# A change to a kernel

A Trainium2 kernel in raw Bass for eight cores. Each change is traced through the code before it is run; then its result is given, and at the end why.

## The inputs

From the reference program:

~~~python
kernel_name = 'mk_sandwich_d1_jaxref_4096_87aedc'
def setup_inputs(seed: int = 0):
    np.random.seed(seed)
    _w = jnp.asarray
    def _L0_attn_setup():
        import jax, jax.numpy as jnp
        import numpy as np
        BLOCK_H = 32
        BLOCK_W = 32
        N_FEAT = 4096
        K_FEAT = 4096
        key = jax.random.key(seed)
        k1, k2, k3 = jax.random.split(key, 3)
        data = jax.random.normal(k1, (4, 1024, K_FEAT), dtype=jnp.float32)
        weight = jax.random.normal(k2, (N_FEAT, K_FEAT), dtype=jnp.float32) * 0.02
        nb, kb = (N_FEAT // BLOCK_H, K_FEAT // BLOCK_W)
        block_pattern = jax.random.randint(k3, (nb, kb), 0, 2, dtype=jnp.int32)
        mask = jnp.repeat(jnp.repeat(block_pattern, BLOCK_H, axis=0), BLOCK_W, axis=1)
        return {'data': data, 'weight': weight, 'mask': mask}
    _L0_attn_in = _L0_attn_setup()
    def _L0_ffn_setup():
        import jax, jax.numpy as jnp
        import numpy as np
        N_EXPERTS = 28
        TOP_K = 2
        RANK = 8
        LORA_ALPHA = 16
        SCALING = LORA_ALPHA / RANK
        TEMP = 1.0
        key = jax.random.key(seed)
        ks = jax.random.split(key, 5)
        B, S, D_IN, D_OUT = (4, 2048, 4096, 4096)
        x = jax.random.normal(ks[0], (B, S, D_IN), dtype=jnp.float32)
        base_W = jax.random.normal(ks[1], (D_OUT, D_IN), dtype=jnp.float32) * (1.0 / np.sqrt(D_IN))
        gate_W = jax.random.normal(ks[2], (N_EXPERTS, D_IN), dtype=jnp.float32) * (1.0 / np.sqrt(D_IN))
        lora_A = jax.random.normal(ks[3], (N_EXPERTS, RANK, D_IN), dtype=jnp.float32) * (1.0 / np.sqrt(D_IN))
        lora_B = jax.random.normal(ks[4], (N_EXPERTS, D_OUT, RANK), dtype=jnp.float32) * 0.01
        return {'x': x, 'base_W': base_W, 'gate_W': gate_W, 'lora_A': lora_A, 'lora_B': lora_B}
    _L0_ffn_in = _L0_ffn_setup()
    _d = {
        "L0_attn_data": _L0_attn_in["data"],
        "L0_attn_weight": _L0_attn_in["weight"],
        "L0_attn_mask": _L0_attn_in["mask"],
        "L0_ffn_base_W": _L0_ffn_in["base_W"],
        "L0_ffn_gate_W": _L0_ffn_in["gate_W"],
        "L0_ffn_lora_A": _L0_ffn_in["lora_A"],
        "L0_ffn_lora_B": _L0_ffn_in["lora_B"],
    }
    _x0 = _d["L0_attn_data"]
    _d["L0_attn_data"] = jax.random.normal(jax.random.fold_in(jax.random.key(seed), 1), (1, 16384, 4096), dtype=_x0.dtype)
    del _x0
    return _d
~~~

## The kernel

This version passes the check below. Parts that the changes do not touch are left out, as marked.

~~~python
import numpy as np
import ml_dtypes
import concourse.bass as bass
import concourse.mybir as mybir
from concourse.bass_utils import run_bass_kernel_spmd
F32 = mybir.dt.float32
BF16 = mybir.dt.bfloat16
I32 = mybir.dt.int32
AF = mybir.ActivationFunctionType
ALU = mybir.AluOpType
AX = mybir.AxisListType
NEG_BIG = -1e30
EPS = 1e-5
RSQRT_SEED = 1597463007.0
D = 4096
T = 2048
NT = 16
KC = 32
SW = 512
NW = 256
# ... lines 21 to 23 left out
AGW = ER + NE
SCALING = 2.0
SLOT = 16 * SW
G0 = list(range(0, 8))
# ... lines 28 to 33 stand in the diff
        self.nw = nw
        self.col = col
        self.pieces = pieces
        self.tiles = tiles
# ... lines 38 to 49 stand in the diff
    for w, tiles in [(w, G0) for w in range(7)] + [(7, ALL)] + [
# ... lines 51 to 61 left out
JA, AG_ITEM, JB = jobs()
LAST_ITEM = JB[-2].pieces[1][0]
# ... lines 64 to 76 stand in the diff
            ages = {w: max(i for i in range(item) if slot_of[i] == w) for w in range(3)}
# ... lines 78 to 80 left out
    for item, where in enumerate(slot_of):
        same = [i for i in range(item) if slot_of[i] == where]
        out.append((where, same[-1] if same else None, len(same)))
# ... lines 84 to 116 stand in the diff
                yield "th", None, [t]
# ... lines 118 to 121 left out
    for job in JB[:8]:
        for sub in job.subs[:2]:
# ... lines 124 to 131 left out
    for sub in JB[7].subs[2:]:
        yield "tg", None, sub
        yield "b", JB[7], sub
    for job in JB[8:-2]:
        for sub in job.subs:
            yield "b", job, sub
    for job in JB[-2:]:
# ... lines 139 to 141 left out
        for job in JB[-2:]:
            yield "b", job, [t]
def narrow(job):
    return job.nw == NW
def direct(job):
    return job in JB[-2:]
class Count:
    def __init__(self):
        self.unit_free = []
# ... lines 151 to 155 left out
        self.rows_done = {}
# ... lines 157 to 163 stand in the diff
                self.rows_done[kind, tiles[0]] = ev
# ... lines 165 to 174 left out
            else:
                for t in tiles:
                    ev += 1
# ... lines 178 to 185 stand in the diff
                    self.mm_of[kind, job.n0, t] = m
                if tiles[-1] == job.tiles[-1]:
                    if len(job.pieces) == 2:
                        first += 1
                        self.item_free[job.pieces[0][0]] = ("ra", first)
# ... lines 191 to 201 stand in the diff
    ag = agf.reshape(KC, 128, AGW).transpose(1, 0, 2)
    lbf = np.zeros((256, D), dtype=f)
    lbf[:ER] = loraB.transpose(0, 2, 1).reshape(ER, D)
# ... lines 205 to 212 stand in the diff
                lb=c(lb, dtype=f).reshape(8, 128, 2 * SW),
                id=idm)
def build(nc, io):
    x_ap, xp_ap, y_ap = io["x"], io["xp"], io["y"]
    wtn, wtw, mk, bw = io["wtn"], io["wtw"], io["mk"], io["bw"]
    ag, lb, id_ap = io["ag"], io["lb"], io["id"]
    stg = {"a": nc.dram_tensor("stga", [NT, 128, D], BF16).ap(),
           "b": nc.dram_tensor("stgb", [NT, 128, D], BF16).ap()}
# ... lines 221 to 223 left out
    sb = lambda name, shape, dt: st_.enter_context(nc.sbuf_tensor(name, shape, dt))
    sem = lambda name: st_.enter_context(nc.semaphore(name))
# ... lines 226 to 255 stand in the diff
        return sst[:, off[name] + i:off[name] + i + n]
    def G(name, i=0, n=1):
        return gx[:, goff[name] + i:goff[name] + i + n]
    def slot(t):
        return xT[:, t * D:(t + 1) * D]
    def lhsT(t, k):
        return xT[:, t * D + k * 128:t * D + (k + 1) * 128]
    def slot3(t):
        return slot(t).rearrange("p (k z) -> p k z", k=KC, z=128)
    def wslot(item, n=SLOT):
        where = PLACE[item][0]
        if where == LAST_SLOT:
            return xT[:, 6 * D:8 * D]
# ... lines 269 to 287 stand in the diff
        b = n % NXR
        return misc[:, b * 2048:(b + 1) * 2048].bitcast(F32)
# ... lines 290 to 295 stand in the diff
    def lbt(j):
# ... lines 297 to 309 left out
    OUT = out_buffers()
    def fo(n):
# ... lines 312 to 321 stand in the diff
    s_x1w = pair("s_x1w"); c_tg = sem("c_tg")
    s_z = [sem(f"s_z{i}") for i in range(3)]
    s_fx = [sem(f"s_fx{i}") for i in range(3)]
    s_out = [sem(f"s_out{i}") for i in range(4)]
# ... lines 326 to 336 stand in the diff
            eng.wait_ge(free_sem[what], n)
# ... lines 338 to 342 left out
    NPIECE = 64
    with nc.Block() as block:
        @block.gpsimd
# ... lines 346 to 356 stand in the diff
                    g.wait_ge(c_mm, CNT.mm_of["b", JB[7].n0, G0[-1]])
                elif before is not None:
                    what, n = CNT.item_free[before]
                    g.wait_ge(free_sem[what], n)
# ... lines 361 to 371 stand in the diff
                    g.wait_ge(c_mm, CNT.jobs_out["b", before.n0,
                                                 before.tiles[-1]])
                else:
                    g.wait_ge(c_mr, NPIECE)
                g.dma_start(lbt(j), lb[JB[j].n0 // SW]).then_inc(s_lb[j % 2], 16)
            def b_piece(j, h):
                item = JB[j].pieces[h][0]
                weights(item, wslot(item), bw[JB[j].n0 // SW][h])
            def b_job(j):
# ... lines 381 to 416 stand in the diff
                a_piece(JA[j], 1)
# ... lines 418 to 431 left out
            b_piece(n - 1, 1)
# ... lines 433 to 449 stand in the diff
            def load_xr(t, c):
                n = t * 4 + c
# ... lines 452 to 457 stand in the diff
                                         c * 1024:(c + 1) * 1024]
# ... lines 459 to 502 left out
        def _(pe):
# ... lines 504 to 506 left out
            def bank(n):
                return ps[n % BANKS]
            def piece_ready(kind, item):
# ... lines 510 to 512 left out
                if kind == "a":
                    pe.wait_ge(c_wm, item + 1)
                else:
                    where, _, uses = PLACE[item]
                    pe.wait_ge(s_w[where], 16 * (uses + 1))
            def token_ready(kind, t):
# ... lines 519 to 525 stand in the diff
                for i, t in enumerate(tiles):
                    z8 = (t % 8) * 256
                    for c in range(2):
                        z = (c * 4 + i) * 128
                        ins = pe.transpose(
                            bank(n)[:].bitcast(BF16)[:, z:z + 128],
# ... lines 532 to 565 stand in the diff
                elif kind == "h":
# ... lines 567 to 575 left out
                    ins.then_inc(c_hs, 1)
                    u += 1
                else:
# ... lines 579 to 581 left out
                    for h, (item, k0, k1) in enumerate(job.pieces):
# ... lines 583 to 588 left out
                        for i, t in enumerate(tiles):
# ... lines 590 to 599 left out
                            if last and low:
                                wait_use(pe, s_lb, j)
                                if ("g", t) not in seen:
                                    seen.add(("g", t))
                                    pe.wait_ge(c_ev, CNT.rows_done["tg", t])
# ... lines 605 to 610 left out
                            if last:
                                ins.then_inc(c_mm, 1)
# ... lines 613 to 633 stand in the diff
                sc.wait_ge(c_ev, CNT.sub_done["b", t])
                for q in range(2):
                    n = 2 * t + q
                    b, uses = OUT[n]
                    if uses:
                        sc.wait_ge(s_out[b], 16 * uses)
# ... lines 640 to 648 stand in the diff
                if kind == "tg":
                    tg += 1
                    sc.wait_ge(c_tg, tg)
                    z = (tiles[0] % 8) * 128
                    sc.activation(
# ... lines 654 to 656 left out
                            "p (k z) -> p k z", k=2, z=512),
# ... lines 658 to 667 stand in the diff
                        sc.activation(slot(t)[:, q * 1024:(q + 1) * 1024],
                                      ps[u % BANKS][:].bitcast(BF16), AF.Copy
# ... lines 670 to 678 stand in the diff
                        sc.wait_ge(c_d, t // 4 + 1)
                        sc.activation(G("e", 0, 4), G("d", 0, 4), AF.Exp
                                      ).then_inc(c_e, 1)
                    u += 1
# ... lines 683 to 689 stand in the diff
                        if direct(job):
# ... lines 691 to 699 stand in the diff
                        sc.activation(p, p, AF.Square,
                                      accum_out=qcol[:, col:col + 1]
                                      ).then_inc(c_ev, 1)
                        ev += 1
                        u += 1
                        if direct(job):
# ... lines 706 to 708 left out
                                final(t - 1)
# ... lines 710 to 729 stand in the diff
            def vf(ins):
                ins.then_inc(c_v, 1)
                nv["n"] += 1
            def vw():
                v.wait_ge(c_v, nv["n"])
            def rsqrt(out, n):
                vw()
                vf(v.tensor_scalar(S("hv", 0, n), S("v1", 0, n), -0.5, None,
                                   ALU.mult))
                vf(v.tensor_scalar(out.bitcast(I32), S("v1", 0, n).bitcast(I32),
                                   -0.5, RSQRT_SEED, ALU.mult, ALU.add))
                for _ in range(3):
                    vw()
                    vf(v.tensor_tensor(S("t4", 0, n), out, out, ALU.mult))
                    vw()
                    vf(v.tensor_tensor(S("t4", 0, n), S("t4", 0, n),
                                       S("hv", 0, n), ALU.mult))
                    vw()
                    vf(v.scalar_tensor_tensor(out, S("t4", 0, n), 1.5, out,
# ... lines 749 to 758 stand in the diff
                                    AX.X, ALU.add).then_inc(c_mr, 1)
                v.wait_ge(c_mr, q0 + n)
                vf(v.tensor_scalar(bm[:, 2 * q0:2 * (q0 + n)],
                                   msum[:, 2 * q0:2 * (q0 + n)], 0.0, None,
                                   ALU.is_gt))
            def masked(job, h):
                item, k0, k1 = job.pieces[h]
                w3 = wslot(item).rearrange("p (k n) -> p k n", k=k1 - k0,
                                           n=job.nw)
# ... lines 768 to 775 stand in the diff
                        c = job.n0 // 32 + b
                        ins = v.tensor_scalar(w3[:, p0:p1, b * 32:(b + 1) * 32],
# ... lines 778 to 793 stand in the diff
                def cols(a):
                    return a[:, t0 * NCA:(t0 + n) * NCA].rearrange(
                        "p (t c) -> p t c", t=n, c=NCA)[:, :, 0:nc_]
                vf(v.tensor_reduce(S("asum", 0, n), cols(acol), AX.X, ALU.add))
                vf(v.tensor_reduce(S("qsum", 0, n), cols(qcol), AX.X, ALU.add))
                vw()
                vf(v.tensor_scalar(S("mu", 0, n), S("asum", 0, n), 1.0 / D,
                                   None, ALU.mult))
                vw()
                vf(v.tensor_tensor(S("t4", 0, n), S("mu", 0, n),
                                   S("mu", 0, n), ALU.mult))
                vw()
                vf(v.scalar_tensor_tensor(S("v1", 0, n), S("qsum", 0, n),
                                          1.0 / D, S("t4", 0, n), ALU.mult,
# ... lines 808 to 816 stand in the diff
                                              S("t4", 0, n), ALU.max, ALU.add))
                else:
                    vf(v.tensor_scalar(S("v1", 0, n), S("v1", 0, n), 0.0, EPS,
                                       ALU.max, ALU.add))
                rsqrt(S(rname, t0, n), n)
                vw()
                vf(v.scalar_tensor_tensor(S(mname, t0, n), S("mu", 0, n), -1.0,
                                          S(rname, t0, n), ALU.mult, ALU.mult))
                vw()
                return n
            def between(t):
# ... lines 828 to 831 left out
                for c in range(4):
# ... lines 833 to 838 left out
                    v.scalar_tensor_tensor(yc, yc, S("rA", t), xr(n), ALU.mult,
                                           ALU.add).then_inc(c_x1, 1)
# ... lines 841 to 847 left out
                vf(v.tensor_scalar(S("v1"), S("mv", 2 * (t % 2) + 1), EPS, None,
                                   ALU.add))
                rsqrt(S("r1", t % 2), 1)
                vw()
            def rows(t):
                wait_use(v, s_x1w, t)
# ... lines 854 to 868 stand in the diff
                    lg = S("lg", i * NE, NE)
                    v.wait_ge(c_hs, t + 1)
# ... lines 871 to 950 left out
            def last(t):
                v.wait_ge(s_fx[t % 3], 16 * (t // 3 + 1))
                for q in range(2):
                    n = 2 * t + q
                    v.wait_ge(c_fa, n - 15)
                    v.tensor_tensor(fo(n), fo(n),
                                    fx(t)[:, 2048 * q:2048 * (q + 1)],
# ... lines 958 to 1012 stand in the diff
# ... lines 1013 to 1029 left out
def kernel(L0_attn_data, L0_attn_weight, L0_attn_mask, L0_ffn_base_W,
           L0_ffn_gate_W, L0_ffn_lora_A, L0_ffn_lora_B):
    n_cores = 8
# ... lines 1033 to 1039 stand in the diff
        np.asarray(L0_ffn_base_W, dtype=np.float32),
        np.asarray(L0_ffn_gate_W, dtype=np.float32),
        np.asarray(L0_ffn_lora_A, dtype=np.float32),
        np.asarray(L0_ffn_lora_B, dtype=np.float32))
# ... lines 1044 to 1046 left out
    io["x"] = nc.dram_tensor("x", [T, D], F32, kind="ExternalInput").ap()
    io["xp"] = nc.dram_tensor("xp", [T, D], F32, kind="ExternalInput").ap()
    io["y"] = nc.dram_tensor("y", [T, D], F32, kind="ExternalOutput").ap()
    for nm, dt_ in (("wtn", F32), ("wtw", F32), ("mk", I32), ("bw", F32),
                    ("ag", F32), ("lb", F32), ("id", BF16)):
        io[nm] = nc.dram_tensor(nm, list(host[nm].shape), dt_,
# ... lines 1053 to 1063 left out
~~~

## The check

Each version is built for the chip and then run in the instruction-level simulator with its race detector on. The run must end, and the outputs must be finite and agree with the reference within bounds. A version can fail by a data race, a semaphore race, a deadlock, NaN or inf, wrong values, a read of memory that it has not written, or a refusal by the build. The simulator fills memory that was never written with NaN and refuses most reads of bytes that still belong to an earlier tile.

## Change 1, to the kernel above

~~~diff
--- before.py
+++ after.py
@@ -28,6 +28,7 @@
 G1 = list(range(8, 16))
 ALL = G0 + G1
 BANKS = 8
+NARROW = 4
 class Job:
     def __init__(self, n0, nw, col, pieces, tiles, sub=4):
         self.n0 = n0
@@ -38,12 +39,12 @@
         self.subs = [tiles[i:i + sub] for i in range(0, len(tiles), sub)]
 def jobs():
     a, b, n = [], [], 0
-    for j in range(2):
+    for j in range(NARROW):
         a.append(Job(j * NW, NW, j, [(n, 0, 32)], ALL))
         n += 1
-    for w, tiles in ((1, ALL), (2, ALL), (3, ALL), (4, G0), (5, G0), (6, G0),
+    for w, tiles in ((2, ALL), (3, ALL), (4, G0), (5, G0), (6, G0),
                      (7, ALL), (6, G1), (5, G1), (4, G1)):
-        a.append(Job(w * SW, SW, w + 1, [(n, 0, 16), (n + 1, 16, 32)], tiles))
+        a.append(Job(w * SW, SW, w + 2, [(n, 0, 16), (n + 1, 16, 32)], tiles))
         n += 2
     ag = [n]
     n += 1
@@ -64,13 +65,11 @@
 MISC_SLOT = 3
 LAST_SLOT = 4
 def places():
-    last_misc = JA[7].pieces[1][0]
+    last_misc = JA[8].pieces[1][0]
     slot_of = []
     for item in range(LAST_ITEM):
-        if item < 2:
-            slot_of.append(item)
-        elif item < last_misc:
-            slot_of.append([MISC_SLOT, 2, 0, 1][(item - 2) % 4])
+        if item < last_misc:
+            slot_of.append([0, 1, 2, MISC_SLOT][item % 4])
         elif item == last_misc:
             slot_of.append(MISC_SLOT)
         else:
@@ -84,33 +83,32 @@
     return out, last_misc
 PLACE, LAST_MISC = places()
 PACE = {2: (7, 11), 3: (7, 15), 4: (6, 11), 5: (6, 15), 6: (5, 11), 7: (5, 15)}
-NCA = 9
+NCA = 10
 NCB = 8
-WARM_TO = 5
-WARM = 16
-SHARED = 7
-AHEAD = 8
-BACKLOG = {7: [0, 1, 2, 3], 9: [4, 5, 6, 7], 11: [8, 9], 13: [10, 11],
-           15: [12, 13, 14, 15]}
+FIRST = """s0 0.0 s1 s2 1.0 s3 2.0 3.0 0.1 1.1 2.1 s4 3.1 s5 4.0 s6 4.1 s7 5.0
+5.1 6.0 6.1 7.0 7.1 0.2 1.2 2.2 s8 3.2 4.2 s9 5.2 s10 6.2 7.2 s11 8.0 8.1 s12
+9.0 9.1 s13 10.0 10.1 s14 11.0 11.1 s15 12.0 8.2 13.0 9.2 14.0 10.2 15.0 12.1
+13.1 14.1 15.1 11.2 12.2 13.2 14.2 15.2""".split()
 BEHIND = ({2: [0], 3: [1], 4: [2], 5: [3, 4], 6: [5], 7: [6, 7]},
           {3: [8], 4: [9], 5: [10], 6: [11, 12], 7: [13], 8: [14], 9: [15]})
 def steps():
-    done = 1
-    yield "tp", None, [0]
-    for t in range(NT):
-        while done < NT and done <= t + (1 if t < 4 else 2):
-            yield "tp", None, [done]
-            done += 1
-        yield "a", JA[0], [t]
-        for e in BACKLOG.get(t, []):
-            yield "a", JA[1], [e]
-    for job in JA[2:8]:
-        for sub in job.subs:
+    for word in FIRST:
+        if word[0] == "s":
+            yield "sm", None, [int(word[1:])]
+        else:
+            t, c = word.split(".")
+            yield "a", JA[int(c)], [int(t)]
+    for sub in JA[3].subs:
+        yield "a", JA[3], sub
+    for job in JA[4:9]:
+        for i, sub in enumerate(job.subs):
             yield "a", job, sub
-    for sub in JA[8].subs[:2]:
-        yield "a", JA[8], sub
+            if job in JA[4:6] and i % 2:
+                yield "vs", None, [4 * (2 * JA.index(job) - 8 + i // 2)]
+    for sub in JA[9].subs[:2]:
+        yield "a", JA[9], sub
     n = 0
-    for job in JA[8:]:
+    for job in JA[9:]:
         for sub in job.subs[-2:]:
             yield "a", job, sub
             for t in BEHIND[0].get(n, []):
@@ -157,7 +155,11 @@
         self.mm_of = {}
         ev = hu = m = first = st = 0
         for kind, job, tiles in steps():
-            if kind in ("tp", "th"):
+            if kind == "sm":
+                self.unit_free.append(("r0", tiles[0] + 1))
+            elif kind == "vs":
+                self.unit_free.append(("v0", tiles[0] // 4 + 1))
+            elif kind == "th":
                 for _ in range(4):
                     ev += 1
                     self.unit_free.append(("ev", ev))
@@ -178,8 +180,7 @@
                     m += 1
                     self.unit_free.append(("ev", ev))
                     self.out_of[kind, job.n0, t] = ev
-                    if not narrow(job) or m % 2:
-                        st += 1
+                    st += 1
                     if not direct(job):
                         self.store_of[kind, t] = st - 1
                     self.sub_done[kind, t] = ev
@@ -191,11 +192,22 @@
                     self.item_free[job.pieces[-1][0]] = ("mm", m)
                     self.jobs_out[kind, job.n0, tiles[-1]] = m
 CNT = Count()
+def units_of(what):
+    out, n = {}, 0
+    for kind, job, tiles in steps():
+        if kind == what:
+            out[tiles[0]] = n
+        n += (4 if kind == "th" else
+              1 if kind in ("tg", "sm", "vs") else len(tiles))
+    return out
+SUM_UNIT = units_of("sm")
+VAR_UNIT = units_of("vs")
 def host_layouts(W, mask, baseW, gateW, loraA, loraB):
     f = np.float32
     wp = W.reshape(8, SW, 128, 32).transpose(0, 2, 3, 1)
-    wtn = np.stack([wp[0][:, :, j * NW:(j + 1) * NW] for j in range(2)])
-    wtw = wp[1:].reshape(7, 128, 2, 16, SW).transpose(0, 2, 1, 3, 4)
+    wtn = np.stack([wp[j // 2][:, :, j % 2 * NW:(j % 2 + 1) * NW]
+                    for j in range(NARROW)])
+    wtw = wp[2:].reshape(6, 128, 2, 16, SW).transpose(0, 2, 1, 3, 4)
     mk = mask.reshape(8, 16, 32, 128, 32).transpose(0, 3, 1, 2, 4)
     bw = baseW.reshape(8, SW, 2, 16, 128).transpose(0, 2, 4, 3, 1)
     agf = np.concatenate([loraA.reshape(ER, D).T, gateW.T], axis=1)
@@ -205,8 +217,8 @@
     lb = lbf.reshape(2, 128, 8, SW).transpose(2, 1, 0, 3)
     idm = np.asarray(np.eye(128).astype(ml_dtypes.bfloat16))
     c = np.ascontiguousarray
-    return dict(wtn=c(wtn, dtype=f).reshape(2, 128, 32 * NW),
-                wtw=c(wtw, dtype=f).reshape(7, 2, 128, 16 * SW),
+    return dict(wtn=c(wtn, dtype=f).reshape(NARROW, 128, 32 * NW),
+                wtw=c(wtw, dtype=f).reshape(6, 2, 128, 16 * SW),
                 mk=c(mk, dtype=np.int32).reshape(8, 128, 16 * 1024),
                 bw=c(bw, dtype=f).reshape(8, 2, 128, 16 * SW),
                 ag=c(ag, dtype=f).reshape(128, KC * AGW),
@@ -226,30 +238,33 @@
     pair = lambda n: [sem(n + "0"), sem(n + "1")]
     xT = sb("xT", [128, NT * D], BF16)
     ring = sb("ring", [128, 3 * SLOT], BF16)
-    misc = sb("misc", [128, 12288], BF16)
+    misc = sb("misc", [128, 16384], BF16)
     evs = sb("evs", [128, 2 * 1024], BF16)
-    reg = sb("reg", [128, 4096], BF16)
+    reg = misc[:, 12288:16384]
+    ones = sb("ones", [128, 128], BF16)
+    sqp = sb("sqp", [128, 4 * 128], F32)
+    sqt = sb("sqt", [128, 128], F32)
     ident = sb("ident", [128, 128], BF16)
     acol = sb("acol", [128, NT * NCA], F32)
     qcol = sb("qcol", [128, NT * NCA], F32)
     bm = sb("bm", [128, 128], F32)
     msum = sb("msum", [128, 128], F32)
     bst = sb("bst", [128, 48], F32)
-    sst = sb("sst", [128, 600], F32)
+    sst = sb("sst", [128, 560], F32)
     ps = [st_.enter_context(nc.psum_tensor(f"ps{i}", [128, 512], F32))
           for i in range(BANKS)]
     off = {}
     cur = 0
-    for name, n in (("mv", 4), ("v1", 4), ("hv", 4), ("t4", 4), ("mv0", 2 * NT),
-                    ("nm0", NT), ("asum", 4), ("qsum", 4), ("mu", 4),
+    for name, n in (("mv", 4), ("v1", 4), ("hv", 4), ("t4", 4), ("v0", NT),
+                    ("one", 1), ("asum", 4), ("qsum", 4), ("mu", 4),
                     ("rA", NT), ("mrA", NT), ("r1", 2), ("fr", 1), ("rB", NT),
                     ("mrB", NT), ("lg", 4 * NE), ("m8", 32), ("i1", 8),
                     ("i2", 8), ("z1", NE), ("z2", NE), ("k1", 4 * NE),
                     ("k2", 4 * NE)):
         off[name] = cur
         cur += n
-    assert cur <= 600
-    gx = sb("gx", [128, 64], F32)
+    assert cur <= 560
+    gx = sb("gx", [128, 36], F32)
     goff = {"d": 0, "e": 4, "o": 8, "p1": 12, "p2": 16, "t": 20, "c1": 24,
             "c2": 28, "t3": 32}
     def S(name, i=0, n=1):
@@ -269,19 +284,16 @@
         if where == MISC_SLOT:
             return misc[:, 0:n]
         return ring[:, where * SLOT:where * SLOT + n]
-    XSET = [0, 1, 2] * 4 + [0, 1, 0, 1]
+    XSET = [0, 1, 2, 3, 0, 1, 2, 3, 0, 1, 2, 4, 0, 2, 4, 0]
     def xprev(t):
         same = [e for e in range(t) if XSET[e] == XSET[t]]
         return same[-1] if same else None
     def xuse(t):
         return sum(XSET[e] == XSET[t] for e in range(t))
-    LAST_IN_MISC = max(t for t in range(NT) if XSET[t] == 0)
-    LAST_IN_RING = max(t for t in range(NT) if XSET[t] == 1)
-    assert LAST_IN_MISC == 14 and LAST_IN_RING == 15
     def xf(t):
-        return (misc[:, 0:8192], ring[:, 2 * SLOT:3 * SLOT], xT[:, 12 * D:14 * D])[XSET[t]].bitcast(F32)
-    def xn(t):
-        return (misc[:, 8192:12288], slot(15), slot(14))[XSET[t]]
+        return (misc[:, 0:8192], xT[:, 12 * D:14 * D], xT[:, 14 * D:16 * D],
+                ring[:, 2 * SLOT:3 * SLOT], misc[:, 8192:16384])[XSET[t]].bitcast(F32)
+    sqb = misc[:, 8192:12288].bitcast(F32)
     NXR = 5
     hfb = misc[:, 10240:12288]
     def xr(n):
@@ -290,6 +302,8 @@
     def mpiece(q):
         if q < 8:
             return xT[:, 8 * D + q * 2048:8 * D + (q + 1) * 2048]
+        if q < 16:
+            return misc[:, 8192 + (q % 4) * 2048:8192 + (q % 4 + 1) * 2048]
         return reg[:, (q % 2) * 2048:(q % 2 + 1) * 2048]
     def hbt(g):
         return reg[:, 0:2048] if g == 0 else misc[:, 0:2048]
@@ -312,10 +326,11 @@
         b = OUT[n][0]
         z = misc[:, 2048 + 4096 * b:2048 + 4096 * (b + 1)] if b < 2 else slot(n // 2)
         return z.bitcast(F32)
-    s_w = [sem(f"s_w{i}") for i in range(5)]; s_wa = sem("s_wa")
+    s_w = [sem(f"s_w{i}") for i in range(5)]
+    s_na = [sem(f"s_na{i}") for i in range(NARROW)]
     s_m = pair("s_m"); s_lb = pair("s_lb")
-    s_x = [sem(f"s_x{i}") for i in range(3)]
-    s_me = [sem(f"s_me{i}") for i in range(8)]
+    s_x = [sem(f"s_x{i}") for i in range(5)]
+    s_me = [sem(f"s_me{i}") for i in range(16)]
     s_st = [sem(f"s_st{i}") for i in range(4)]; s_id = sem("s_id")
     s_y = [sem(f"s_y{i}") for i in range(2)]
     s_xr = [sem(f"s_xr{i}") for i in range(NXR)]
@@ -326,11 +341,13 @@
     c_fr = sem("c_fr"); c_fa = sem("c_fa")
     c_tp = sem("c_tp"); c_mm = sem("c_mm"); c_hs = sem("c_hs")
     c_ra = sem("c_ra"); c_ev = sem("c_ev"); c_hu = sem("c_hu")
-    c_xn = sem("c_xn"); c_xq = sem("c_xq"); c_r0 = sem("c_r0"); c_mr = sem("c_mr")
+    c_xc = sem("c_xc"); c_sm = sem("c_sm"); c_r0 = sem("c_r0"); c_mr = sem("c_mr")
+    c_on = sem("c_on"); c_sq = sem("c_sq"); c_sr = sem("c_sr"); c_vs = sem("c_vs")
+    c_v0 = sem("c_v0")
     c_wm = sem("c_wm"); c_v = sem("c_v"); c_x1 = sem("c_x1")
     c_h = sem("c_h"); c_d = sem("c_d")
     c_e = sem("c_e"); c_y = sem("c_y")
-    free_sem = {"ev": c_ev, "hu": c_hu, "hs": c_hs, "ra": c_ra, "mm": c_mm}
+    free_sem = {"r0": c_r0, "v0": c_v0, "ev": c_ev, "hu": c_hu, "hs": c_hs, "ra": c_ra, "mm": c_mm}
     def wait_bank(eng, u):
         if u >= BANKS:
             what, n = CNT.unit_free[u - BANKS]
@@ -346,11 +363,32 @@
         def _(g):
             def mask_of(q0, n):
                 for q in range(q0, q0 + n):
-                    if q >= 10:
-                        g.wait_ge(c_mr, q - 1)
+                    if q == 12:
+                        g.wait_ge(c_r0, max(t for t in range(NT) if XSET[t] == 4) + 1)
+                    if q >= 16:
+                        g.wait_ge(c_mr, max(q - 1, 16))
                     g.dma_start(mpiece(q), mk[q // 8][:, (q % 8) * 2048:
                                                       (q % 8 + 1) * 2048]
-                                ).then_inc(s_me[q] if q < 8 else s_m[q % 2], 16)
+                                ).then_inc(s_me[q] if q < 16 else s_m[q % 2], 16)
+            def token_rows(t):
+                if xprev(t) is not None:
+                    g.wait_ge(c_r0, xprev(t) + 1)
+                elif XSET[t] == 4:
+                    g.wait_ge(c_mr, 12)
+                g.dma_start(xf(t), xp_ap[t * 128:(t + 1) * 128, :]
+                            ).then_inc(s_x[XSET[t]], 16)
+            def columns(c):
+                item = JA[c].pieces[0][0]
+                where, _, uses = PLACE[item]
+                w = wslot(item)
+                if c == 2:
+                    g.wait_ge(c_r0, max(t for t in range(NT) if XSET[t] == 3) + 1)
+                if c == 3:
+                    g.wait_ge(c_r0, max(t for t in range(NT) if XSET[t] == 0) + 1)
+                g.dma_start(w[:, 0:SLOT // 2], wtn[c][:, 0:SLOT // 2]
+                            ).then_inc(s_na[c], 16)
+                g.dma_start(w[:, SLOT // 2:SLOT], wtn[c][:, SLOT // 2:SLOT]
+                            ).then_inc(s_w[where], 16)
             def weights(item, dst, src):
                 where, before, _ = PLACE[item]
                 if item == LAST_ITEM:
@@ -361,11 +399,7 @@
                 g.dma_start(dst, src).then_inc(s_w[where], 16)
             def a_piece(job, h):
                 item = job.pieces[h][0]
-                if job.nw == NW:
-                    src = wtn[job.n0 // NW]
-                else:
-                    src = wtw[job.n0 // SW - 1][h]
-                weights(item, wslot(item), src)
+                weights(item, wslot(item), wtw[job.n0 // SW - 2][h])
             def low_rank(j):
                 if j >= 2:
                     before = JB[j - 2]
@@ -381,36 +415,28 @@
                 low_rank(j)
                 b_piece(j, 0)
                 b_piece(j, 1)
-            def normalised(t):
-                g.wait_ge(c_r0, t + 1)
-                g.wait_ge(c_tp, 4 * (xprev(t) + 1))
-                g.tensor_scalar(xn(t)[:, 2048:4096], xf(t)[:, 2048:4096],
-                                S("nm0", t), None, ALU.add).then_inc(c_xq, 1)
+            token_rows(0)
             mask_of(0, 4)
-            g.dma_start(ring[:, 0:SLOT // 2], wtn[0][:, 0:SLOT // 2]).then_inc(s_wa, 16)
-            g.dma_start(ring[:, SLOT // 2:SLOT], wtn[0][:, SLOT // 2:SLOT]
-                        ).then_inc(s_w[0], 16)
-            for t in range(NT):
-                if t == 3:
-                    mask_of(4, 4)
-                    a_piece(JA[1], 0)
-                if t >= SHARED:
-                    normalised(t)
-                if t == 4:
-                    mask_of(8, 2)
-                if t in (8, 10, 12):
-                    mask_of(t + 2, 2)
-                if t == LAST_IN_MISC:
-                    g.wait_ge(c_xn, LAST_IN_MISC + 1)
-                    g.wait_ge(c_xq, LAST_IN_MISC + 1 - SHARED)
-                    a_piece(JA[2], 0)
-            g.wait_ge(c_xn, LAST_IN_RING + 1)
-            g.wait_ge(c_xq, LAST_IN_RING + 1 - SHARED)
-            a_piece(JA[2], 1)
+            columns(0)
+            for t in range(1, 4):
+                token_rows(t)
+            mask_of(4, 4)
+            columns(1)
+            for t in range(4, 8):
+                token_rows(t)
+            mask_of(8, 4)
+            columns(2)
+            for t in range(8, NT):
+                token_rows(t)
+            mask_of(12, 4)
+            columns(3)
             mask_of(16, 8)
-            a_piece(JA[3], 0)
-            made = 24
-            for j in range(3, len(JA)):
+            a_piece(JA[4], 0)
+            a_piece(JA[4], 1)
+            mask_of(24, 8)
+            a_piece(JA[5], 0)
+            made = 32
+            for j in range(5, len(JA)):
                 if made < NPIECE:
                     mask_of(made, 8)
                     made += 8
@@ -433,17 +459,6 @@
         @block.sync
         def _(sy):
             sy.dma_start(ident[:], id_ap).then_inc(s_id, 16)
-            for t in range(NT):
-                if xprev(t) is not None:
-                    sy.wait_ge(c_xn, xprev(t) + 1)
-                    if xprev(t) >= SHARED:
-                        sy.wait_ge(c_xq, xprev(t) + 1 - SHARED)
-                if t == 1:
-                    sy.wait_ge(s_me[2], 16)
-                if t == 2:
-                    sy.wait_ge(s_w[0], 16)
-                sy.dma_start(xf(t), xp_ap[t * 128:(t + 1) * 128, :]
-                             ).then_inc(s_x[XSET[t]], 16)
             def load_y(t):
                 wait_store(sy, CNT.store_of["a", t])
                 sy.dma_start(slot(t), stg["a"][t]).then_inc(s_y[t % 2], 16)
@@ -452,6 +467,8 @@
                 if n == 0:
                     what, m = CNT.item_free[LAST_MISC]
                     sy.wait_ge(free_sem[what], m)
+                if n == 4:
+                    sy.wait_ge(c_sr, 2 * NT)
                 if n >= NXR:
                     sy.wait_ge(c_x1, n - NXR + 1)
                 sy.dma_start(xr(n), x_ap[t * 128:(t + 1) * 128,
@@ -519,7 +536,10 @@
                 if (kind, t) in seen:
                     return
                 seen.add((kind, t))
-                pe.wait_ge(c_ev, CNT.rows_done["tp" if kind == "a" else "th", t])
+                if kind == "a":
+                    pe.wait_ge(c_r0, t + 1)
+                else:
+                    pe.wait_ge(c_ev, CNT.rows_done["th", t])
             def turn_gated(n, tiles):
                 pe.wait_ge(c_hu, tiles[-1] + 1)
                 wait_bank(pe, n)
@@ -532,34 +552,42 @@
                             hfb[:, z8 + c * 128:z8 + (c + 1) * 128],
                             ident[:])
                 ins.then_inc(c_tg, 1)
-            def warm(n):
-                wait_bank(pe, n)
-                for k in range(WARM):
-                    pe.matmul(bank(n)[:], lhsT(0, k), slot(0)[:, 0:512],
-                              start=True, stop=True)
             gated = None
             for kind, job, tiles in steps():
                 if kind == "tg":
                     gated = (u, tiles)
                     u += 1
-                elif kind in ("tp", "th"):
+                elif kind == "sm":
                     t = tiles[0]
-                    if kind == "tp":
-                        if t == 0:
-                            pe.wait_ge(s_id, 16)
-                        pe.wait_ge(c_xn, t + 1)
-                        rows = xn(t)
-                    else:
-                        pe.wait_ge(c_h, t + 1)
-                        rows = slot(t)
+                    if t == 0:
+                        pe.wait_ge(c_on, 2)
+                    pe.wait_ge(c_xc, t + 1)
+                    wait_bank(pe, u)
+                    for k in range(KC):
+                        ins = pe.matmul(bank(u)[:, 0:128], ones[:], lhsT(t, k),
+                                        start=(k == 0), stop=(k == KC - 1))
+                    ins.then_inc(c_sm, 1)
+                    u += 1
+                elif kind == "vs":
+                    pe.wait_ge(c_sr, 2 * (tiles[0] + 4))
+                    wait_bank(pe, u)
+                    for i in range(4):
+                        ins = pe.matmul(bank(u)[:, i:i + 1],
+                                        sqp[:, i * 128:(i + 1) * 128], S("one"),
+                                        start=True, stop=True)
+                    ins.then_inc(c_vs, 1)
+                    u += 1
+                elif kind == "th":
+                    t = tiles[0]
+                    if t == 0:
+                        pe.wait_ge(s_id, 16)
+                    pe.wait_ge(c_h, t + 1)
                     for q in range(4):
                         wait_bank(pe, u)
-                        if kind == "tp" and q == 2 and t >= SHARED:
-                            pe.wait_ge(c_xq, t + 1 - SHARED)
                         for k in range(8):
                             ins = pe.transpose(
                                 bank(u)[:].bitcast(BF16)[:, k * 128:(k + 1) * 128],
-                                rows[:, (8 * q + k) * 128:(8 * q + k + 1) * 128],
+                                slot(t)[:, (8 * q + k) * 128:(8 * q + k + 1) * 128],
                                 ident[:])
                         ins.then_inc(c_tp, 1)
                         u += 1
@@ -613,21 +641,30 @@
                             elif tiles[-1] == job.tiles[-1] and t == tiles[-1]:
                                 ins.then_inc(c_ra, 1)
                     u += len(tiles)
-                    if job is JA[0] and tiles[0] <= WARM_TO:
-                        warm(u)
         @block.scalar
         def _(sc):
             u = 0
             tp = 0
             m = 0
             ev = 0
-            def normalised(t):
-                sc.wait_ge(c_r0, t + 1)
-                if xprev(t) is not None:
-                    sc.wait_ge(c_tp, 4 * (xprev(t) + 1))
-                n = 2048 if t >= SHARED else D
-                sc.activation(xn(t)[:, 0:n], xf(t)[:, 0:n], AF.Identity,
-                              bias=S("nm0", t)).then_inc(c_xn, 1)
+            def rounded(t):
+                sc.wait_ge(s_x[XSET[t]], 16 * (xuse(t) + 1))
+                if t == 8:
+                    sc.wait_ge(c_mr, 8)
+                if t == 12:
+                    sc.wait_ge(c_r0, max(e for e in range(NT) if XSET[e] == 1) + 1)
+                if t == 14:
+                    sc.wait_ge(c_r0, max(e for e in range(NT) if XSET[e] == 2) + 1)
+                sc.activation(slot(t), xf(t), AF.Copy).then_inc(c_xc, 1)
+            def squares(n):
+                t, h = n // 2, n % 2
+                sc.wait_ge(c_r0, NT)
+                if n == 0:
+                    sc.wait_ge(c_mr, 16)
+                else:
+                    sc.wait_ge(c_sr, n)
+                sc.activation(sqb, slot(t)[:, 2048 * h:2048 * (h + 1)], AF.Square
+                              ).then_inc(c_sq, 1)
             def final(t):
                 sc.wait_ge(c_fr, t - 7)
                 sc.wait_ge(s_z[t % 3], 16 * (t // 3 + 1))
@@ -640,9 +677,7 @@
                     sc.activation(fo(n), fz(t)[:, 2048 * q:2048 * (q + 1)],
                                   AF.Identity, bias=S("mrB", t),
                                   scale=S("rB", t)).then_inc(c_fa, 1)
-            def ahead(t):
-                return min(t + 1 if t < AHEAD else t + 2, NT - 1)
-            normalised(0)
+            rounded(0)
             tg = 0
             d = 0
             for kind, job, tiles in steps():
@@ -658,10 +693,14 @@
                         AF.Copy).then_inc(c_ev, 1)
                     ev += 1
                     u += 1
-                elif kind in ("tp", "th"):
+                elif kind == "sm":
+                    if tiles[0] + 1 < NT:
+                        rounded(tiles[0] + 1)
+                    u += 1
+                elif kind == "vs":
+                    u += 1
+                elif kind == "th":
                     t = tiles[0]
-                    if kind == "tp" and 8 <= t < 12:
-                        sc.wait_ge(c_mr, 2 * (t - 7))
                     for q in range(4):
                         tp += 1
                         sc.wait_ge(c_tp, tp)
@@ -670,9 +709,6 @@
                                       ).then_inc(c_ev, 1)
                         ev += 1
                         u += 1
-                    if kind == "tp":
-                        for e in range(ahead(t - 1) + 1, ahead(t) + 1):
-                            normalised(e)
                 elif kind == "h":
                     t = tiles[0]
                     if t % 4 == 3:
@@ -683,7 +719,6 @@
                 else:
                     for t in tiles:
                         col = t * NCA + job.col
-                        half = m % 2 if narrow(job) else 0
                         m += 1
                         sc.wait_ge(c_mm, m)
                         p = ps[u % BANKS][:, 0:job.nw]
@@ -691,9 +726,9 @@
                             sc.wait_ge(c_y, 2 * (t - 2))
                             out = fz(t)[:, job.n0:job.n0 + job.nw]
                         else:
-                            if half == 0 and d >= 4:
+                            if d >= 4:
                                 sc.wait_ge(s_st[d % 4], 16 * (d // 4))
-                            e0 = (d % 4) * SW + half * NW
+                            e0 = (d % 4) * SW
                             out = evs[:, e0:e0 + job.nw]
                         sc.activation(out, p, AF.Copy,
                                       accum_out=acol[:, col:col + 1])
@@ -710,20 +745,15 @@
                             if job is JB[-1] and t == G1[-1]:
                                 final(t)
                             continue
-                        if narrow(job) and half == 0:
-                            first = t
-                            continue
-                        if narrow(job):
-                            src = evs[:, e0 - NW:e0 + NW].rearrange(
-                                "p (a n) -> p a n", a=2, n=NW)
-                            dst = stg[kind][first:t + 1, :,
-                                            job.n0:job.n0 + NW].transpose([1, 0, 2])
-                        else:
-                            src = evs[:, e0:e0 + SW]
-                            dst = stg[kind][t][:, job.n0:job.n0 + SW]
+                        src = evs[:, e0:e0 + job.nw]
+                        dst = stg[kind][t][:, job.n0:job.n0 + job.nw]
                         sc.wait_ge(c_ev, ev)
                         sc.dma_start(dst, src).then_inc(s_st[d % 4], 16)
                         d += 1
+                        if job in JA[4:6] and (t // 4) % 2 == 0:
+                            e = 16 * (JA.index(job) - 4) + 8 * (t // 8) + 2 * (t % 4)
+                            squares(e)
+                            squares(e + 1)
         @block.vector
         def _(v):
             nv = {"n": 0}
@@ -749,10 +779,10 @@
                                               ALU.add, ALU.mult))
             def mask_of(q0, n):
                 for q in range(q0, q0 + n):
-                    if q < 8:
+                    if q < 16:
                         v.wait_ge(s_me[q], 16)
                     else:
-                        v.wait_ge(s_m[q % 2], 16 * (q // 2 - 3))
+                        v.wait_ge(s_m[q % 2], 16 * (q // 2 - 7))
                     v.tensor_reduce(msum[:, 2 * q:2 * q + 2],
                                     mpiece(q).rearrange("p (b z) -> p b z",
                                                         b=2, z=1024),
@@ -768,8 +798,8 @@
                 where, _, uses = PLACE[item]
                 vw()
                 parts = [(0, k1 - k0, s_w[where], 16 * (uses + 1))]
-                if item == 0:
-                    parts = [(0, 16, s_wa, 16), (16, 32, s_w[0], 16)]
+                if narrow(job):
+                    parts = [(0, 16, s_na[item], 16), (16, 32, s_w[where], 16)]
                 for p0, p1, signal, value in parts:
                     v.wait_ge(signal, value)
                     for b in range(job.nw // 32):
@@ -778,16 +808,31 @@
                                               w3[:, p0:p1, b * 32:(b + 1) * 32],
                                               bm[:, c:c + 1], None, ALU.mult)
                 ins.then_inc(c_wm, 1)
-            def token_stats(t):
-                v.wait_ge(s_x[XSET[t]], 16 * (xuse(t) + 1))
-                for c in range(8):
-                    vf(v.bn_stats(bst[:, 6 * c:6 * c + 6],
-                                  xf(t)[:, 512 * c:512 * (c + 1)]))
-                vw()
-                vf(v.bn_aggr(S("mv0", 2 * t, 2), bst[:]))
-                vw()
-                v.tensor_scalar(S("nm0", t), S("mv0", 2 * t), -1.0, None,
-                                ALU.mult).then_inc(c_r0, 1)
+            def centred(t):
+                v.wait_ge(c_sm, t + 1)
+                v.scalar_tensor_tensor(
+                    slot3(t), ps[SUM_UNIT[t] % BANKS][:, 0:128].unsqueeze(1
+                                                       ).to_broadcast([128, KC, 128]),
+                    -1.0 / D, xf(t).rearrange("p (k z) -> p k z", k=KC, z=128),
+                    ALU.mult, ALU.add).then_inc(c_r0, 1)
+            def square_sums(g4):
+                for n in range(8 * g4, 8 * g4 + 8):
+                    i, h = (n // 2) % 4, n % 2
+                    if n % 8 == 0 and g4:
+                        v.wait_ge(c_vs, g4)
+                    v.wait_ge(c_sq, n + 1)
+                    sums = sqp[:, i * 128:(i + 1) * 128]
+                    v.tensor_reduce(sqt[:] if h else sums,
+                                    sqb.rearrange("p (k z) -> p z k", k=16, z=128),
+                                    AX.X, ALU.add).then_inc(c_sr, 1)
+                    if h:
+                        v.wait_ge(c_sr, n + 1)
+                        vf(v.tensor_tensor(sums, sums, sqt[:], ALU.add))
+                        vw()
+            def first_var(g4):
+                v.wait_ge(c_vs, g4 + 1)
+                v.tensor_scalar(S("v0", 4 * g4, 4), ps[VAR_UNIT[4 * g4] % BANKS][:, 0:4],
+                                1.0 / D, None, ALU.mult).then_inc(c_v0, 1)
             def out_stats(kind, tiles, nc_, rname, mname):
                 v.wait_ge(c_ev, CNT.sub_done[kind, tiles[-1]])
                 t0, n = tiles[0], len(tiles)
@@ -808,9 +853,8 @@
                                           ALU.subtract))
                 vw()
                 if kind == "a":
-                    var0 = S("mv0", 2 * t0, 2 * n).rearrange(
-                        "p (t c) -> p t c", t=n, c=2)[:, :, 1:2]
-                    vf(v.tensor_scalar(S("t4", 0, n).unsqueeze(2), var0, EPS,
+                    v.wait_ge(c_v0, 4)
+                    vf(v.tensor_scalar(S("t4", 0, n), S("v0", t0, n), EPS,
                                        EPS * EPS, ALU.mult, ALU.add))
                     vw()
                     vf(v.scalar_tensor_tensor(S("v1", 0, n), S("v1", 0, n), 0.0,
@@ -854,15 +898,7 @@
                 v.tensor_scalar(slot(t), slot(t), S("mv", 2 * (t % 2)),
                                 S("r1", t % 2), ALU.subtract,
                                 ALU.mult).then_inc(c_h, 1)
-            def unit_of_h():
-                out, n = {}, 0
-                for kind, job, tiles in steps():
-                    if kind == "h":
-                        out[tiles[0]] = n
-                    n += (4 if kind in ("tp", "th") else
-                          1 if kind == "tg" else len(tiles))
-                return out
-            hu = unit_of_h()
+            hu = units_of("h")
             def gates(tiles):
                 for i, t in enumerate(tiles):
                     p = ps[hu[t] % BANKS]
@@ -958,55 +994,72 @@
                                     ALU.add).then_inc(c_y, 1)
             vf(v.memset(S("i1", 0, 8), NEG_BIG))
             vf(v.memset(S("i2", 0, 8), NEG_BIG))
-            token_stats(0)
-            mask_of(0, 4)
-            token_stats(1)
+            v.memset(ones[:], 1.0).then_inc(c_on, 1)
+            v.memset(S("one"), 1.0).then_inc(c_on, 1)
+            mask_of(0, 1)
+            centred(0)
+            mask_of(1, 3)
             masked(JA[0], 0)
-            token_stats(2)
+            centred(1)
+            centred(2)
             mask_of(4, 2)
-            token_stats(3)
-            mask_of(6, 1)
-            token_stats(4)
-            mask_of(7, 1)
-            token_stats(5)
-            token_stats(6)
+            centred(3)
+            mask_of(6, 2)
             masked(JA[1], 0)
-            for t in range(7, NT):
-                token_stats(t)
-                if t in (8, 10, 12, 14):
-                    mask_of(t, 2)
+            for t in range(4, 7):
+                centred(t)
+            mask_of(8, 4)
+            centred(7)
             masked(JA[2], 0)
-            masked(JA[2], 1)
+            for t in range(8, NT):
+                centred(t)
+            mask_of(12, 4)
+            masked(JA[3], 0)
             mask_of(16, 8)
-            masked(JA[3], 0)
+            masked(JA[4], 0)
+            masked(JA[4], 1)
             mask_of(24, 8)
-            made = 32
-            for j in range(3, 8):
-                masked(JA[j], 1)
-                masked(JA[j + 1], 0)
-                if made < NPIECE:
-                    mask_of(made, 8)
-                    made += 8
+            masked(JA[5], 0)
+            square_sums(0)
+            masked(JA[5], 1)
+            first_var(0)
+            square_sums(1)
+            mask_of(32, 8)
+            first_var(1)
+            masked(JA[6], 0)
+            masked(JA[6], 1)
+            square_sums(2)
+            mask_of(40, 8)
+            first_var(2)
+            square_sums(3)
+            mask_of(48, 8)
+            first_var(3)
+            masked(JA[7], 0)
+            masked(JA[7], 1)
+            mask_of(56, 8)
+            masked(JA[8], 0)
             masked(JA[8], 1)
             masked(JA[9], 0)
+            masked(JA[9], 1)
+            masked(JA[10], 0)
             between(0)
             between(1)
             rows(0)
-            masked(JA[9], 1)
+            masked(JA[10], 1)
             between(2)
             rows(1)
-            masked(JA[10], 0)
+            masked(JA[11], 0)
             between(3)
             rows(2)
             between(4)
             rows(3)
-            masked(JA[10], 1)
-            masked(JA[11], 0)
+            masked(JA[11], 1)
+            masked(JA[12], 0)
             between(5)
             rows(4)
             between(6)
             rows(5)
-            masked(JA[11], 1)
+            masked(JA[12], 1)
             between(7)
             rows(6)
             rows(7)
@@ -1033,7 +1086,7 @@
     x = np.ascontiguousarray(
         np.asarray(L0_attn_data, dtype=np.float32).reshape(-1, D))
     xp = np.ascontiguousarray(
-        x.reshape(-1, 128, 32).transpose(0, 2, 1)).reshape(-1, D)
+        x.reshape(-1, 128, 128, 32).transpose(0, 2, 3, 1)).reshape(-1, D)
     host = host_layouts(
         np.asarray(L0_attn_weight, dtype=np.float32),
         np.asarray(L0_attn_mask, dtype=np.int32),
~~~

### Trace

1. Hunks in order.
- `NARROW = 4`; `jobs()` makes four narrow jobs and nine wide A jobs, column index `w + 2`.
- `places()`: A items rotate over ring slots 0, 1, 2 and misc.
- `FIRST` and `steps()`: units `sm` and `vs` replace `tp`.
- `Count`, `units_of`: new `r0` and `v0` bank releases; a store for every tile.
- Host: `wtn`, `wtw` and `xp` re-laid.
- SBUF: misc grows to 16384 columns, `reg` becomes its tail, new `ones`, `sqp`, `sqt`.
- `XSET`, `xf`, `sqb`, `mpiece`, semaphores `s_na`, `s_me`, `c_xc`, `c_sm`, `c_sr`, `c_vs`, `c_v0`.
- gpsimd: token loads, `columns`, new mask order. sync loses the token loads and gains the `c_sr` wait at n = 4.
- PE: `sm` and `vs` matmuls. Scalar: `rounded`, `squares`. Vector: `centred`, `square_sums`, `first_var`, new order. `xp` is transposed on the host.

2. Shapes and items. A items: 4 + 18 = 22, as before (2 + 20). `JA[8]` is w = 6 with items 12 and 13, so `last_misc` is 13 as before. The largest column is 7 + 2 = 9, and `NCA = 10`. The `sst` names add to 552, under 560; gx ends at 32 + 4 = 36. `xp` rows become (tile, p), columns k*128 + token, with feature p*32 + k; `wp` uses `reshape(8, SW, 128, 32)`, the same split. These agree.

3. Space. xT 131072, ring 49152, misc 32768, evs 4096, ones 256, sqp 2048, sqt 512, ident 256, acol and qcol 1280, bm and msum 1024, bst 192, sst 2240, gx 144: 225040 bytes. The earlier version gives 222368 by the same sum. The Trainium skill's SBUF page puts the active size at 224 KiB = 229376 and about 208 KiB after the descriptor scratch. The passing total already exceeds 212992, so the scratch is not a full 16 KiB here; 4336 bytes remain to the active size. Lines 221 to 223 and 297 to 309 are unseen. No refusal is shown.

4. Does a token buffer get overwritten early? `XSET` 1 (t = 1, 5, 9) lies over slots 12 and 13; `rounded(12)` waits `c_r0` 10, which is `centred(9)`. `XSET` 2 ends at t = 13 over slots 14 and 15; `rounded(14)` waits 14. Masks 0..7 lie in slots 8..11; `rounded(8)` waits `c_mr` 8. Token 11 enters misc[8192:16384] after `c_mr` 12; mask 12 waits `c_r0` 15, past token 14. `columns(2)` waits 8 and `columns(3)` waits 16. Each reuse has its wait.

5. Does the opening stall? At `s7` scalar issues `rounded(8)`, needing token 8, which gpsimd issues after `columns(2)` waits `c_r0` 8. `centred(7)` needs `c_sm` 8, and PE's `s7` needs `c_xc` 8, given at `sm` 6. Unit 17 needs unit 9 (1.1), already evacuated. Vector does masks 8..11 first, whose loads precede `columns(2)`. It runs. Near the end, `rounded(14)` at `sm` 13 needs `centred(13)`, whose `c_xc` 14 came at `sm` 12. The opening completes.

6. Operands of `centred`: one PSUM input broadcast over k, one fp32 SBUF input, bf16 output. That is within the skill's limit of one PSUM tensor input for VectorE. The slot is overwritten after `c_sm`, so the sum's reads are done. The four `vs` matmuls with `start=True` go to different columns and accumulate nothing; `first_mm` clears bits and leaves data.

7. Squares chain. With `JA[4]`, sub 0, e = 0, 2, 4, 6, so scalar issues `squares(0)` to `squares(7)`. `squares(1)` waits `c_sr` 1. Vector reaches `square_sums(0)` after `masked(JA[5], 0)`, whose item 6 needs ring slot 2 released by 15.2. That has run, so the chain moves. sqb is rewritten only after `c_sr` n.

8. Is sqp finished when PE reads it? Vector, n = 7 (i = 3, h = 1): `v.tensor_reduce(sqt[:] if h else sums, ...).then_inc(c_sr, 1)` brings `c_sr` to 8. Only afterwards come `v.wait_ge(c_sr, n + 1)` and `vf(v.tensor_tensor(sums, sums, sqt[:], ALU.add))`, which writes sqp[:, 384:512] and increments `c_v`. PE's `vs` for token 0 holds `pe.wait_ge(c_sr, 2 * (tiles[0] + 4))`, that is 8, then for i = 3 reads `sqp[:, i * 128:(i + 1) * 128]`.

 The wait is met by the reduce, before the add. For i = 0..2 the add is covered, since it precedes the next reduce. For i = 3 nothing orders the add before the matmul: PE waits on no `c_v`, and `wait_bank` concerns an older unit. This is a write and a read of the same SBUF bytes, unordered.

9. Is that point reached? `vs` follows sub 1 of `JA[4]`. Its `u - 8` unit is the first tile of sub 0, evacuated ahead of the squares for later tiles. Both halves of `JA[4]` are masked before `square_sums(0)`. PE therefore can sit at `c_sr` 8 when the eighth reduce finishes, and the four matmuls start while the add is issued. The same pattern recurs at 16, 24 and 32.

10. Later gpsimd order. After `a_piece(JA[5], 0)`, `made = 32`; at j = 5 the loop calls `mask_of(32, 8)` and then, at the listed line after it, `a_piece(JA[j], 1)`. Piece 34 holds `g.wait_ge(c_mr, max(q - 1, 16))` = 33. After masks 24..31 vector has given 32; the 33rd comes from `mask_of(32, 8)`, placed after `masked(JA[5], 1)`. That call waits `s_w[3]` at 32 for item 7 (misc, one earlier use, item 3). Item 7's load sits behind piece 34 in gpsimd's queue.

 Nothing else printed loads item 7, so gpsimd and vector wait on each other for ever. In the old order mask 24..31 stood ahead of `masked(JA[3], 1)`; the new order puts the mask group behind the second half.

11. Remaining places. `load_xr` n = 4 waits `c_sr` 32, covering sqb's last reader. `first_var` reads its bank after `c_vs` and its release is `v0`; sound.

12. Weighing. Two faults stand, neither dependent on timing: the unordered add against the variance matmul (step 8) and the queue cycle at piece 34 (step 10). The race is executed first: `square_sums(0)` precedes `masked(JA[5], 1)` on vector, and PE's first `vs` needs nothing past it. The forecast is that the race detector reports sqp first; a hang would follow if it did not.

Verdict before the run: it fails with a data race (chance of passing: 3 in 100).

### Result

The version failed with a data race.

~~~text
RaceCondition: Single-core race (core 0)
READ(sqp) without proper synchronization with prior op WRITE(sqp) which is DVE instruction #184, but this READ is only synchronized with DVE instructions through #183.
Prior Instruction I-14765 : DVE TensorTensor out=[dt.float32@sqp_set+384:[[512, 128], [1, 128]]] in=[dt.float32@sqp_set+384:[[512, 128], [1, 128]], dt.float32@sqt_set:[[128, 128], [1, 128]]] op=AluOpType.add  update:S[c_v]++1
Current Instruction I-3696 :  PE Matmult out=[dt.float32@ps0_set+3:[[512, 128], [1, 1]]] in=[dt.float32@sst_set+32:[[560, 128], [1, 1]], dt.float32@sqp_set+384:[[512, 128], [1, 128]]] start_tensor_calc=True stop_tensor_calc=True tile_size=(128, 128) tile_position=(0, 0)  update:S[c_vs]++1
~~~

## Trying a fix

Step 8: `DVE instruction #184` is the `sqp+384` add, counted on `c_v`; PE's `c_sr` wait covers DVE instructions through #183 only. The adds need their own counted semaphore. Step 10's cycle recurs at piece 42 before `masked(JA[6], 1)`; both mask groups must precede their second halves.

~~~diff
--- before.py
+++ after.py
@@ -344,5 +344,5 @@
     c_xc = sem("c_xc"); c_sm = sem("c_sm"); c_r0 = sem("c_r0"); c_mr = sem("c_mr")
     c_on = sem("c_on"); c_sq = sem("c_sq"); c_sr = sem("c_sr"); c_vs = sem("c_vs")
-    c_v0 = sem("c_v0")
+    c_v0 = sem("c_v0"); c_sa = sem("c_sa")
     c_wm = sem("c_wm"); c_v = sem("c_v"); c_x1 = sem("c_x1")
     c_h = sem("c_h"); c_d = sem("c_d")
@@ -570,5 +570,5 @@
                     u += 1
                 elif kind == "vs":
-                    pe.wait_ge(c_sr, 2 * (tiles[0] + 4))
+                    pe.wait_ge(c_sa, tiles[0] + 4)
                     wait_bank(pe, u)
                     for i in range(4):
@@ -828,6 +828,7 @@
                     if h:
                         v.wait_ge(c_sr, n + 1)
-                        vf(v.tensor_tensor(sums, sums, sqt[:], ALU.add))
-                        vw()
+                        v.tensor_tensor(sums, sums, sqt[:], ALU.add
+                                        ).then_inc(c_sa, 1)
+                        v.wait_ge(c_sa, n // 2 + 1)
             def first_var(g4):
                 v.wait_ge(c_vs, g4 + 1)
@@ -1022,13 +1023,13 @@
             masked(JA[5], 0)
             square_sums(0)
+            mask_of(32, 8)
             masked(JA[5], 1)
             first_var(0)
             square_sums(1)
-            mask_of(32, 8)
             first_var(1)
             masked(JA[6], 0)
+            mask_of(40, 8)
             masked(JA[6], 1)
             square_sums(2)
-            mask_of(40, 8)
             first_var(2)
             square_sums(3)
~~~

`c_sa` reaches 4, 8, 12 and 16 only after each group's fourth add, so the variance matmuls read finished sums, and vector's own wait still protects `sqt`. Masks 32 to 47 now drain before items 7 and 9 are awaited. One semaphore is added and no SBUF. The risk is a further fault in the later order or in left-out lines, moderate because the items keep their old numbering. Chance of passing: 77 in 100.

The patched version passed the check.

The run confirms that the `sqp` race is gone and that the new order ends; the patched version was not run on a chip. It cures the race, adding only `c_sa` and no wait between engines. The hang was never run alone, so the two moves are not proven by the run. "both mask groups must precede" is too strong: gpsimd could load items 7 and 9 first. "The adds need their own counted semaphore" is too strong as well: a PE wait on `c_v` for the fourth add's count would order the same pair. Given up: items 7 and 9 are masked only after masks 32 to 39 and 40 to 47.

## Why change 1 failed

The deciding rule is in the code and the message: a compute instruction's increment covers that instruction, the earlier compute instructions of its engine and what it had already waited for, but nothing that its engine issues later. The adds for i = 0 to 2 were covered because each is issued before the reduce that brings `c_sr` to 8; the fourth is issued after it. Before the change there was no `sqp`: `bn_stats` and `bn_aggr` gave the variance on vector itself.

A chip could be harmed: by the Trainium skill's overview page engines run in parallel, ordered only by semaphores, so the matmul could read the half sum of tile 3 before the add. How far that would move the output is not run; `v0` enters only multiplied by `EPS`.

The trace in hindsight. Step 8 decided it, and the message confirms it. Recounted and holding: `sst` names 552, 225040 bytes, `c_sr` 8 after n = 7, item 7 needing `s_w[3]` at 32.

Step 10's cycle also recounts: piece 34 waits for 33, vector has given 32, and `masked(JA[5], 1)` stands ahead of `mask_of(32, 8)`. The trace stopped there; one group later piece 42 waits for 41 with 40 given, and item 9 sits behind it. The failing run stopped at the race, so the hang is not run. The patched version has neither cycle: `mask_of(32, 8)` precedes `masked(JA[5], 1)`, and `mask_of(40, 8)` precedes `masked(JA[6], 1)`. Masks 48 to 55 already stood ahead of `masked(JA[7], 1)`.

Step 3 leaned on unseen allocations; the build going through settles that doubt.

To carry over. When a two-stage result on one engine is handed to another, check that the count the consumer waits for is given by the last write of those bytes, by a later compute instruction or an explicit drain of the writing engine, or by an instruction that comes after such a drain or after a wait for that write. Check the last trip especially, where no following instruction may cover it. When work is reordered on two queues, recount each load's wait against the instructions that stand ahead of its release, and do so for every later group too.
